# A change to a kernel

A Trainium2 kernel in raw Bass. Each change is traced through the code before it is run; then its result is given, and at the end why.

## The inputs

From the reference program:

~~~python
kernel_name = 'mk_gnn_preln_d4_gnn_r16_35f5d2'
~~~

The reference program's inputs, by name, type and shape:

~~~text
x: float32 [6250, 64]
src: int32 [200000]
dst: int32 [200000]
edge_weight1: float32 [200000, 1]
L1_gnn_W1: float32 [64, 32]
L1_gnn_a_src1: float32 [32]
L1_gnn_a_dst1: float32 [32]
L1_gnn_b1: float32 [32]
L1_gnn_W2: float32 [32, 64]
L1_gnn_a_src2: float32 [64]
L1_gnn_a_dst2: float32 [64]
L1_gnn_b2: float32 [64]
L2_gnn_weight: float32 [64, 64]
L2_gnn_att: float32 [128]
L2_gnn_bias: float32 [64]
L3_gnn_W1: float32 [129, 128]
L3_gnn_b1: float32 [128]
L3_gnn_W2: float32 [257, 64]
L3_gnn_b2: float32 [64]
~~~

## The kernel

This version passes the check below. Parts that the changes do not touch are left out, as marked.

~~~python
import concourse.bass as bass
from concourse import mybir
from contextlib import ExitStack
N = 6250
E = 200000
D = 64
BLK = 128
NB = -(-N // BLK)
NP = NB * BLK
CHUNKS = 7
CB = NB // CHUNKS
CW = CB * BLK
HALF = CW // 2
NH = 2 * CHUNKS
GRP = 7
NGRP = NB // GRP
TQ = -(-HALF // BLK)
LAP = TQ * BLK - HALF
WIN = 16
NWIN = NP // WIN
HT = 16
TILES = -(-E // (BLK * HT)) * HT
G = -(-TILES // BLK)
FULL = (E // BLK) // BLK
KEY = 64
A0 = 25
A1 = NB - A0
BQ = NWIN // 4
SUB = 8
SUBS = BLK // SUB
ST = 3
CAP = ST * BLK
PACK = 512
WS = 7
SS = 4
WH = HALF // WIN
UNIT = 0.25
LN_EPS = 1e-5
DEN_EPS = 1e-16
NORM_EPS = 1e-12
SLOPE = 0.2
# ... lines 42 to 45 left out
ALU = mybir.AluOpType
LINK = mybir.dt.uint8
ACT = mybir.ActivationFunctionType
AX = mybir.AxisListType
def gnn_kernel(nc, ap, out):
    ctx = ExitStack()
    with ctx:
        def sb(name, shape, dt):
            return ctx.enter_context(nc.sbuf_tensor("sb_" + name, shape, dt))
        def sem(name):
            return ctx.enter_context(nc.semaphore(name))
        counts = nc.dram_tensor("counts", (NH + 1, BLK, NB, HALF), fp16, kind="Internal").ap()
        linked = nc.dram_tensor("linked", (NP + HALF, NP), LINK, kind="Internal").ap()
        bounds_dram = nc.dram_tensor("bounds_dram", (2, NWIN), i32, kind="Internal").ap()
        records = nc.dram_tensor("records", (TILES * BLK + PACK, 2), fp32, kind="Internal").ap()
        starts_dram = nc.dram_tensor("starts_dram", (2 * NWIN,), i32, kind="Internal").ap()
        X = sb("X", [BLK, NB, D], fp32)
        ident = sb("ident", [BLK, BLK], fp32)
        ident16 = sb("ident16", [BLK, BLK], fp16)
        unit16 = sb("unit16", [BLK, BLK], fp16)
        unscale = sb("unscale", [D + 1, D + 1], fp32)
        zero16 = sb("zero16", [BLK, BLK], fp16)
        iota_f = sb("iota_f", [BLK, BLK], fp32)
        iota_b = sb("iota_b", [BLK, BLK], fp16)
        zero_b = sb("zero_b", [BLK, 4 * NB], bf16)
        ones = sb("ones", [BLK, BLK], fp32)
        fold = sb("fold", [BLK, D + 1], fp32)
        part = sb("part", [BLK, 1], fp32)
        out_deg = sb("out_deg", [BLK, NB], fp32)
        ea_sum = sb("ea_sum", [BLK, NB], fp32)
        deg = sb("deg", [BLK, NB], fp32)
        sub_rows = sb("sub_rows", [BLK, 2, SUBS], fp32)
        misfit = sb("misfit", [BLK, 4], fp32)
        ARENA = 184 * 1024
        arena = sb("arena", [BLK, ARENA // 4], fp32)
        def view(offset, shape, dt):
            size = 1 if dt == LINK else 2 if dt in (fp16, bf16) else 4
            for s in shape[1:]:
                size *= s
            words = -(-size // 4)
            assert offset % 4 == 0 and offset + 4 * words <= ARENA, (offset, shape)
            v = arena[0:shape[0], offset // 4:offset // 4 + words]
            if dt != fp32:
                v = v.bitcast(dt)
            if len(shape) == 3:
                v = v[:, 0:shape[1] * shape[2]].rearrange("p (a b) -> p a b", a=shape[1])
            if len(shape) == 4:
                v = v[:, 0:shape[1] * shape[2] * shape[3]].rearrange("p (a b c) -> p a b c", a=shape[1], b=shape[2])
            return v, offset + 4 * words
        psum = ctx.enter_context(nc.psum_tensor("psum", [BLK, 8, 512], fp32))
        def banks(first, count):
            return psum[:, first:first + count, :].rearrange("p k n -> p (k n)")
        SL = 4
        stage, o = view(0, [BLK, 2, NB * HALF], fp16)
# ... lines 100 to 209 left out
        def phase_end(eng, k):
            eng.drain().then_inc(phase_done, 1)
            eng.wait_ge(phase_done, 5 * k)
        def phase_reached(eng):
            eng.drain().then_inc(phase_done, 1)
        block = ctx.enter_context(nc.Block())
        halves16 = unit16[:].rearrange("p (t n) -> p t n", t=2)
        def part_at(i, q):
            return i * (2 * BLK - LAP) + BLK if q else i * (2 * BLK)
        def ap1(v):
            return v.rearrange("p o n -> p (o n)")
        CS = 4
        LS = 7
        HIN, o = view(0, [BLK, NB, D], fp32)
        AGG, o = view(o, [BLK, NB * (D + 1)], fp32)
        at = o
        H12, o = view(o, [BLK, NB, 2 * D], bf16)
        H3, o = view(o, [BLK, NB, D + 1], bf16)
        HF, _ = view(at, [BLK, NB * (D + 1)], fp32)
        cnt, at = view(o, [BLK, CS, GRP * CW], fp16)
# ... lines 230 to 232 left out
        at = o
        ROW2, o = view(o, [BLK, NP], fp32)
        junk, _ = view(at, [BLK, NP], fp16)
        US, _ = view(at, [BLK, NB, 2 * D], fp32)
        DE, _ = view(at - 4 * NP, [BLK, NB, 2], fp32)
        XC, at = view(at - 4 * NP, [BLK, NB, D], fp32)
        SQ, at = view(at, [BLK, NB, D], fp32)
        GI, _ = view(o + 2 * CW * 4, [BLK, NB, D], fp32)
        YE, o = view(o, [BLK, 5, CW], fp32)
        PW, o = view(o, [BLK, 4, CW], fp32)
        TA, o = view(o, [BLK, CW], fp32)
        TB, o = view(o, [BLK, CW], fp32)
        TD = YE[:, 0, :]
        DET = YE[0:2, 1, :]
        MA, MB = ROW1[:, CW:2 * CW], ROW1[:, 2 * CW:3 * CW]
# ... lines 248 to 255 left out
        low = sb("low", [BLK, 1], fp32)
# ... lines 257 to 259 left out
        row = {k: sb("row_" + k, [BLK, n], fp32) for k, n in
               (('L1_gnn_b1', 32), ('L1_gnn_b2', D), ('L2_gnn_bias', D), ('L3_gnn_b2', D), ('we2', D))}
# ... lines 262 to 281 left out
        cnt_in = [sem("cnt_in%d" % g) for g in range(NGRP)]
        cnt_free = sem("cnt_free")
# ... lines 284 to 287 left out
        agg_done = sem("agg_done")
        agg_kept = sem("agg_kept")
        agg_turned = sem("agg_turned")
# ... lines 291 to 303 left out
        TURN = 4
        ROWS = CHUNKS * NB
        def load_counts(sp, L):
            with sp.Fori(0, CHUNKS) as c:
                for g in range(NGRP):
                    before = g - CS if g >= CS else g - NGRP + (CS if g + CS < NGRP else 0)
                    sp.wait_ge(cnt_free, c * NGRP + (L * ROWS // GRP + CS + 1 + before))
                    to = cnt[:, g % CS, :].rearrange("p (a t d) -> p a t d", a=GRP, t=2)
                    for t in range(2):
                        sp.dma_start(to[:, :, t, :], counts[bass.ds(c * 2 + (t + 1), 1), :, g * GRP:(g + 1) * GRP, :].rearrange("o b a d -> b (o a) d")
                                     ).then_inc(cnt_in[g], 16)
        def slot(r, slots):
            return slots if r == NB - 1 else r % slots
        def counts_of(g, j):
            return cnt[:, g % CS, j * CW:(j + 1) * CW]
        @block.sync
        def _(sp):
# ... lines 321 to 372 left out
            with sp.If(fast == 1):
                with sp.Fori(0, NWIN // WS) as i:
                    for s in range(WS):
                        sp.wait_ge(rel_ready, i * WS + s + 1)
                        packed = sp.value_load(starts[0:1, bass.ds(i * 2 * WS + 2 * s, 1)], min_val=0, max_val=(TILES * BLK - CAP) * PACK)
                        for k in range(2):
                            first = packed // PACK + packed % PACK if k else packed // PACK
                            sp.dma_start(rec[:, s, k, :], records[bass.ds(first, CAP), :].rearrange("(p t) c -> p (t c)", p=BLK)).then_inc(rec_in[s], 16)
            with sp.If(fast == 0):
                with sp.Fori(0, NH) as h:
# ... lines 383 to 431 left out
        def _(pool):
# ... lines 433 to 453 left out
            def self_loops(h):
                pool.wait_ge(stage_full, h + 1)
                odd = h % 2
                for k in range(3):
                    blk_at = (h // 2) * CB + odd * 4 + k
                    at = stage[:, bass.ds(odd, 1), bass.ds(blk_at * HALF + odd * (BLK // 2) + k * BLK, BLK)]
                    nc.gpsimd.tensor_tensor(ap1(at), ap1(at), unit16[:], ALU.add)
                at = stage[:, bass.ds(odd, 1), bass.ds(((h // 2) * CB + 3) * HALF + 3 * BLK - odd * 3 * BLK, BLK // 2)]
                nc.gpsimd.tensor_tensor(ap1(at), ap1(at), ap1(halves16[:, bass.ds(odd, 1), :]), ALU.add)
                pool.drain().then_inc(stage_ready, 1)
            fast = pool.value_load(starts[0:1, 2 * NWIN:2 * NWIN + 1], min_val=0, max_val=1)
            with pool.If(fast == 1):
# ... lines 466 to 468 left out
                def keys_of(w, s, i, whole):
                    pool.wait_ge(rec_in[s], i * 128 + 32 * (whole + 1))
                    pool.wait_ge(keys_ready, w + 1)
                    both = rec[:, s, :, :].rearrange("p k (t c) -> p (k t) c", c=2)
                    nc.gpsimd.tensor_tensor(key_rel[:, s, :], both[:, :, 0], neg_key[:, bass.ds(w, 1)].broadcast_to([BLK, 2 * ST]), ALU.add)
                    nc.gpsimd.tensor_copy(src_rel[:, s, :], both[:, :, 1]).then_inc(rel_ready, 1)
                AHEAD = 6
# ... lines 476 to 491 left out
        def _(dve):
            def root(k):
                dve.drain().then_inc(root_in, 1)
                dve.wait_ge(root_out, k)
                nc.vector.reciprocal(stat[1][:], stat[1][:])
                dve.drain()
            def per_node(v, width=D):
                return v[:].unsqueeze(2).broadcast_to([BLK, NB, width])
            def per_feature(v, width=D):
                return v[:].unsqueeze(1).broadcast_to([BLK, NB, width])
            def layernorm_relu(k, XC=XC, SQ=SQ, HIN=HIN):
                nc.vector.tensor_reduce(stat[0][:], X[:], AX.X, ALU.add)
                dve.drain()
                nc.vector.tensor_scalar(stat[0][:], stat[0][:], 1.0 / D, None, ALU.mult)
                dve.drain()
                nc.vector.tensor_tensor(XC[:], X[:], per_node(stat[0]), ALU.subtract)
                dve.drain()
                nc.vector.tensor_tensor(SQ[:], XC[:], XC[:], ALU.mult)
                dve.drain()
                nc.vector.tensor_reduce(stat[2][:], SQ[:], AX.X, ALU.add)
                dve.drain()
                nc.vector.tensor_scalar(stat[2][:], stat[2][:], 1.0 / D, LN_EPS, ALU.mult, ALU.add)
                root(k)
                nc.vector.tensor_tensor(HIN[:], XC[:], per_node(stat[1]), ALU.mult)
                dve.drain()
                nc.vector.tensor_scalar(HIN[:], HIN[:], 0.0, None, ALU.max)
                dve.drain()
            def split_features(HIN=HIN, XC=XC, H12=H12, H3=H3):
                nc.vector.tensor_copy(H12[:, :, 0:D], HIN[:])
                nc.vector.memset(H3[:, :, D:D + 1], 1.0)
                dve.drain()
                nc.vector.tensor_tensor(XC[:], HIN[:], H12[:, :, 0:D], ALU.subtract)
                dve.drain()
                nc.vector.tensor_copy(H12[:, :, D:2 * D], XC[:])
                dve.drain()
                nc.vector.tensor_tensor(H3[:, :, 0:D], XC[:], H12[:, :, D:2 * D], ALU.subtract)
            def l0_features(HIN, XC, SQ, H12, H3):
                layernorm_relu(1, XC, SQ, HIN)
                nc.vector.tensor_copy(stat[2][:], out_deg[:])
                root(2)
                nc.vector.tensor_tensor(HIN[:], HIN[:], per_node(stat[1]), ALU.mult)
                dve.drain()
                split_features(HIN, XC, H12, H3)
            dve.wait_ge(iotas_done, 1)
            nc.vector.tensor_copy(iota_b[:], iota_f[:])
            nc.vector.tensor_scalar(ident[:], iota_f[:], part[:, 0:1], None, ALU.is_equal)
            dve.drain()
            nc.vector.tensor_copy(ident16[:], ident[:])
            nc.vector.tensor_scalar(unit16[:], ident[:], UNIT, None, ALU.mult)
            nc.vector.tensor_scalar(unscale[:], ident[0:D + 1, 0:D + 1], 1.0 / UNIT, None, ALU.mult)
            nc.vector.memset(fold[:], 0.0)
            dve.drain()
            nc.vector.tensor_tensor(fold[:, 0:D], ident[:, 0:D], ident[:, D:2 * D], ALU.add)
            dve.drain()
            nc.vector.tensor_scalar(fold[:, 0:D], fold[:, 0:D], 1.0 / UNIT, None, ALU.mult)
            nc.vector.tensor_scalar(sub_rows[:, 1, :], iota_f[:, 0:SUBS], float(SUB), None, ALU.mult)
            dve.drain()
            nc.vector.tensor_scalar(sub_rows[:, 0, :], sub_rows[:, 1, :], part[:, 0:1], 0.0, ALU.subtract, ALU.is_gt)
            dve.drain()
            nc.vector.tensor_scalar(sub_rows[:, 1, :], sub_rows[:, 1, :], part[:, 0:1], float(-SUB), ALU.subtract, ALU.is_gt)
            dve.drain()
            nc.vector.tensor_tensor(sub_rows[:, 1, :], sub_rows[:, 1, :], sub_rows[:, 0, :], ALU.subtract)
            dve.wait_ge(edges_in, 12 * 16)
            nc.vector.tensor_copy(raw[:, 3, :], dst_i[:])
            nc.vector.tensor_single_scalar(tmp_i[:], src_i[:], 7, ALU.arith_shift_right)
            dve.drain()
            nc.vector.tensor_copy(raw[:, 2, :], tmp_i[:])
            dve.drain()
# ... lines 560 to 563 left out
            dst3 = raw[:, 3, :].rearrange("p (g e) -> p g e", g=G)
            nc.vector.tensor_reduce(tile_lo[:], dst3, AX.X, ALU.min)
            nc.vector.tensor_reduce(tile_hi[:], dst3, AX.X, ALU.max)
            nc.vector.memset(hilo[:], 0.0)
            dve.drain()
# ... lines 569 to 708 left out
                                                    key_iota.rearrange("p a d -> p (a d)"), key_t[:, bass.ds(i * 2 + t, 1)],
                                                    neg_key[:, bass.ds(w, 1)], ALU.subtract, ALU.is_equal)
                            last = nc.vector.tensor_scalar(ap1(hot_src[:, bass.ds(v % SL, 1), t * BLK:(t + 1) * BLK]), iota_b[:],
                                                    srcb_t[:, bass.ds(i * 2 + t, 1)], None, ALU.is_equal)
                        last.then_inc(keys_ready, 1)
                        dve.reg_add(visits, visits, 1)
            phase_end(dve, 4)
            def count_sums(n):
                with dve.Fori(0, CHUNKS) as c:
                    dve.wait_ge(agg_turned, c + n)
                    dve.wait_ge(agg_done, c + (n + 1))
                    nc.vector.tensor_copy(TB[0:D + 1, :].rearrange("p (t d) -> p t d", t=2), psum[0:D + 1, 2:4, 0:HALF]).then_inc(agg_kept, 1)
            AGG3 = AGG[:, 0:NB * (D + 1)].rearrange("p (a f) -> p a f", a=NB)
            for (_, fo, _, a_both, a_rows, _, _, _) in att:
                nc.vector.tensor_scalar(a_rows[:], ones[0:fo, :], a_both[:, 0:1], None, ALU.mult)
            with dve.If(fast == 0):
                l0_features(HIN, XC, SQ, H12, H3)
            with dve.If(fast == 1):
                nc.vector.tensor_tensor(HIN[:], L12[:, :, 0:D], L12[:, :, D:2 * D], ALU.add)
                dve.drain()
                nc.vector.tensor_tensor(HIN[:], HIN[:], L3p[:, :, 0:D], ALU.add)
            phase_end(dve, 5)
            with dve.If(fast == 0):
                count_sums(0)
            phase_end(dve, 6)
            nc.vector.tensor_copy(deg[:], AGG3[:, :, D])
            nc.vector.tensor_tensor(XC[:], AGG3[:, :, 0:D], HIN[:], ALU.subtract)
            dve.drain()
            nc.vector.tensor_scalar(stat[2][:], deg[:], -1.0, 1.0, ALU.add, ALU.max)
            root(3)
            nc.vector.tensor_tensor(XC[:], XC[:], per_node(stat[1]), ALU.mult)
# ... lines 740 to 743 left out
            for l, (ki, fo, W, a_both, a_rows, _, _, _) in enumerate(att):
# ... lines 745 to 794 left out
                def exponent(r, c):
                    nc.vector.scalar_tensor_tensor(YE[:, slot(r, 4), :], ROW1[:, bass.ds(c * CW, CW)], sj8[:, r:r + 1],
                                                   ROW2[:, bass.ds(c * CW, CW)], ALU.add, ALU.max).then_inc(y_ready, 1)
                def chunk(c, last):
                    for r in range(NB):
                        if r + 2 < NB or not last:
                            if r >= 2 and r + 2 != NB - 1:
                                back = 2 if r + 2 < NB else 3
                                dve.wait_ge(p_ready, c * NB + (l * ROWS + r + 1 - back))
                            exponent((r + 2) % NB, c + (r + 2) // NB)
                        g, j = divmod(r, GRP)
                        if j == 0:
                            dve.wait_ge(cnt_in[g], c * 32 + 32 * ((1 + l) * CHUNKS + 1))
                        dve.wait_ge(e_ready, c * NB + (l * ROWS + r + 1))
                        if r < NB - 1:
                            dve.wait_ge(p_used, c * NB + (l * ROWS + (r if r < 3 else r + 1)))
                        nc.vector.scalar_tensor_tensor(PW[:, slot(r, 3), :], YE[:, slot(r, 4), :], 1.0, counts_of(g, j),
                                                       ALU.min, ALU.mult).then_inc(p_ready, 1)
                        if j == GRP - 1:
                            dve.drain().then_inc(cnt_free, 1)
                exponent(0, 0)
                exponent(1, 0)
# ... lines 817 to 821 left out
                XO = XC[:, :, 0:fo]
# ... lines 823 to 828 left out
                if l == 0:
                    nc.vector.tensor_tensor(XO, XO, per_feature(row['L1_gnn_b1'], fo), ALU.add)
                    dve.drain()
                    nc.vector.tensor_scalar(HIN[:, :, 0:fo], XO, 0.0, None, ALU.max)
                    dve.drain()
                if l == 1:
# ... lines 835 to 839 left out
                if l == 2:
# ... lines 841 to 846 left out
                    dve.wait_ge(root_out, 6)
                    nc.vector.tensor_scalar(stat[1][:], stat[1][:], NORM_EPS, None, ALU.max)
                    dve.drain()
                    nc.vector.reciprocal(stat[1][:], stat[1][:])
                    dve.drain()
                    nc.vector.tensor_tensor(XO, XO, per_node(stat[1]), ALU.mult)
                    dve.drain()
                    nc.vector.tensor_tensor(X[:], X[:], XO, ALU.add)
                    dve.drain()
                    layernorm_relu(7)
            split_features()
            phase_end(dve, 19)
            count_sums(4 * CHUNKS)
            phase_end(dve, 20)
            nc.vector.tensor_tensor(US[:, :, 0:D], HIN[:], per_node(deg), ALU.mult)
            nc.vector.tensor_copy(US[:, :, D:2 * D], AGG3[:, :, 0:D])
            nc.vector.tensor_copy(DE[:, :, 0], deg[:])
            nc.vector.tensor_copy(DE[:, :, 1], ea_sum[:])
            dve.drain().then_inc(mlp_copied, 1)
            def degrees_out(c):
                dve.wait_ge(mlp_turned, c + 1)
                nc.vector.tensor_copy(DET, banks(2, 2)[0:2, 0:CW]).then_inc(mlp_kept, 1)
            def dense_out(c):
                dve.wait_ge(mlp_out2, c + 1)
                both = banks(4, 2)[:, 0:CW].rearrange("p (a f) -> p a f", a=CB)
                nc.vector.tensor_copy(GI[:, bass.ds(c * CB, CB), :], both[:, :, 0:D])
                nc.vector.tensor_copy(HIN[:, bass.ds(c * CB, CB), :], both[:, :, D:2 * D])
                dve.drain().then_inc(mlp_stored, 1)
            degrees_out(0)
            with dve.Fori(0, CHUNKS - 1) as c:
                dve.wait_ge(mlp_out, c + 1)
                degrees_out(c + 1)
                dense_out(c)
            dense_out(CHUNKS - 1)
            split_features()
            phase_end(dve, 21)
            count_sums(5 * CHUNKS)
            phase_end(dve, 22)
            nc.vector.tensor_tensor(GI[:], GI[:], per_feature(row['L3_gnn_b2']), ALU.add)
            nc.vector.tensor_copy(XC[:], per_feature(row['we2']))
            dve.drain()
            nc.vector.tensor_tensor(GI[:], GI[:], per_node(deg), ALU.mult)
            nc.vector.tensor_tensor(XC[:], XC[:], per_node(ea_sum), ALU.mult)
            dve.drain()
            nc.vector.tensor_tensor(GI[:], GI[:], AGG3[:, :, 0:D], ALU.add)
            dve.drain()
            nc.vector.tensor_tensor(GI[:], GI[:], XC[:], ALU.add)
            dve.drain()
            nc.vector.tensor_scalar(GI[:], GI[:], 0.0, None, ALU.max)
            dve.drain()
            nc.vector.tensor_reduce(stat[0][:], GI[:], AX.X, ALU.max)
            dve.drain()
            nc.vector.tensor_tensor(GI[:], GI[:], per_node(stat[0]), ALU.subtract)
            dve.drain().then_inc(root_in, 1)
            dve.wait_ge(root_out, 8)
            nc.vector.tensor_reduce(stat[2][:], SQ[:], AX.X, ALU.add)
            dve.drain().then_inc(root_in, 1)
            dve.wait_ge(root_out, 9)
            nc.vector.tensor_tensor(GI[:], GI[:], per_node(stat[1]), ALU.subtract)
            dve.drain()
            nc.vector.tensor_tensor(X[:], X[:], GI[:], ALU.add)
            phase_end(dve, 23)
        @block.tensor
        def _(pe):
# ... lines 911 to 955 left out
                def chunk_back():
                    for b in range(CB):
                        to = psum[:, 6, b * (D + 1):(b + 1) * (D + 1)]
                        nc.tensor.matmul(to, LA[:, b * BLK:(b + 1) * BLK], fold[:], start=True, stop=False)
                        last = nc.tensor.matmul(to, LB[0:D + 1, b * BLK:(b + 1) * BLK], unscale[:], start=False, stop=True)
                    last.then_inc(chunk_turned, 1)
# ... lines 962 to 1002 left out
            with pe.If(fast == 0):
# ... lines 1004 to 1009 left out
                def turn(slot, at, r, n):
                    pe.wait_ge(turned_kept, n + 1)
                    for j in range(GRP):
                        last = nc.tensor.matmul(banks(4, 2)[:, j * BLK:(j + 1) * BLK],
                                                ap1(stage[:, bass.ds(slot, 1), bass.ds((r * GRP + j) * HALF + at, BLK)]),
                                                ident16[:], start=True, stop=True)
                    last.then_inc(turned, 1)
                with pe.Fori(0, NH) as h:
                    with pe.Fori(0, 2) as pair:
                        for odd in range(2):
                            q = pair * 2 + odd
                            with pe.Fori(0, GRP) as r:
# ... lines 1022 to 1025 left out
                                buf = (q + r) % 2
                                def bank(k, n0, n1, buf=buf):
                                    return ap1(psum[:, bass.ds(buf * 2 + k, 1), n0:n1])
                                for k in range(2):
# ... lines 1030 to 1053 left out
            phase_end(pe, 4)
            def count_sums(L, kept):
                def turn_back():
                    for b in range(CB):
                        to = psum[:, 4, b * (D + 1):(b + 1) * (D + 1)]
                        nc.tensor.matmul(to, TA[:, b * BLK:(b + 1) * BLK], fold[:], start=True, stop=False)
                        last = nc.tensor.matmul(to, TB[0:D + 1, b * BLK:(b + 1) * BLK], unscale[:], start=False, stop=True)
                    last.then_inc(agg_turned, 1)
                def chunk(c, first):
                    for g in range(NGRP):
                        pe.wait_ge(cnt_in[g], c * 32 + 32 * (L * CHUNKS + 1))
                        for j in range(GRP):
                            r = g * GRP + j
                            for k, part_of in enumerate((H12[:, r, :], H3[:, r, :])):
                                for t in range(2):
                                    to = psum[:, 2 * k + t, 0:HALF] if k == 0 else psum[0:D + 1, 2 * k + t, 0:HALF]
                                    last = nc.tensor.matmul(to, part_of, counts_of(g, j)[:, t * HALF:(t + 1) * HALF],
                                                            start=(r == 0), stop=(r == NB - 1))
                        if g < NGRP - 1:
                            last.then_inc(cnt_free, 1)
                        if g == 0 and not first:
                            turn_back()
                    last.then_inc(agg_done, 1)
                    pe.wait_ge(agg_kept, c * 2 + (kept + 2))
                    pe.sem_inc(cnt_free, 1)
                chunk(0, True)
                with pe.Fori(1, CHUNKS) as c:
                    chunk(c, False)
                turn_back()
            phase_end(pe, 5)
            with pe.If(fast == 0):
                count_sums(0, 0)
            phase_end(pe, 6)
            for l, (ki, fo, W, a_both, a_rows, _, _, _) in enumerate(att):
                n = l * CHUNKS + 1
                def turn_input(c):
                    pe.wait_ge(input_placed, c * 2 + (2 * n - 1))
                    for b in range(CB):
                        last = nc.tensor.matmul(banks(0, 2)[0:ki, b * BLK:(b + 1) * BLK], TA[:, b * ki:(b + 1) * ki], ident[:],
                                                start=True, stop=True)
                    last.then_inc(input_turned, 1)
                def features(c):
                    pe.wait_ge(input_placed, c * 2 + 2 * n)
                    for b in range(CB):
                        nc.tensor.matmul(psum[:, 2, b * fo:(b + 1) * fo], TB[0:ki, b * BLK:(b + 1) * BLK], W[:], start=True, stop=True)
                    for t in range(2):
                        last = nc.tensor.matmul(psum[0:fo, 3 + t, 0:HALF], W[:], TB[0:ki, t * HALF:(t + 1) * HALF], start=True, stop=True)
                    last.then_inc(feats_done, 1)
                def scores(c):
                    pe.wait_ge(feats_kept, c * 2 + 2 * n)
                    pe.wait_ge(scores_kept, c + n)
                    for t in range(2):
                        nc.tensor.matmul(psum[:, 5 + t, 0:HALF], a_rows[:], YE[0:fo, 0, t * HALF:(t + 1) * HALF], start=True, stop=True)
                    for b in range(CB):
                        last = nc.tensor.matmul(psum[:, 7, 2 * b:2 * b + 2], YE[0:fo, 0, b * BLK:(b + 1) * BLK], a_both[:], start=True, stop=True)
                    last.then_inc(scores_done, 1)
                if l == 0:
                    pe.sem_inc(scores_kept, 1)
                turn_input(0)
                with pe.Fori(0, CHUNKS - 1) as c:
# ... lines 1114 to 1131 left out
                if l == 0:
                    pe.sem_inc(p_used, 3)
                def turn_back():
                    for b in range(CB):
                        last = nc.tensor.matmul(psum[:, 4, b * (fo + 1):(b + 1) * (fo + 1)], TA[0:fo + 1, b * BLK:(b + 1) * BLK],
                                                ident[0:fo + 1, 0:fo + 1], start=True, stop=True)
                    last.then_inc(agg_turned, 1)
                def chunk(c, first):
                    for r in range(NB):
                        pe.wait_ge(p_ready, c * NB + (l * ROWS + r + 1))
                        for t in range(2):
                            last = nc.tensor.matmul(psum[0:fo + 1, t, 0:HALF], HF[:, r * (fo + 1):(r + 1) * (fo + 1)],
                                                    PW[:, slot(r, 3), t * HALF:(t + 1) * HALF], start=(r == 0), stop=(r == NB - 1))
                        last.then_inc(p_used, 1)
                        if r == TURN and not first:
                            turn_back()
                    pe.drain().then_inc(agg_done, 1)
                    pe.wait_ge(agg_kept, c + (2 * CHUNKS + l * CHUNKS + 1))
                chunk(0, True)
                with pe.Fori(1, CHUNKS) as c:
                    chunk(c, False)
                turn_back()
                phase_end(pe, 10 + 4 * l)
            phase_end(pe, 19)
            count_sums(4, CHUNKS * 5)
            phase_end(pe, 20)
            pe.sem_inc(mlp_stored, 1)
            def turn_input(c):
                pe.wait_ge(mlp_copied, c + 2)
                for b in range(CB):
                    nc.tensor.transpose(banks(0, 2)[:, b * BLK:(b + 1) * BLK], MA[:, b * BLK:(b + 1) * BLK], ident[:])
                    last = nc.tensor.transpose(banks(2, 2)[0:2, b * BLK:(b + 1) * BLK], TD[:, b * 2:b * 2 + 2], ident[:])
                last.then_inc(mlp_turned, 1)
            def first_layer(c):
                pe.wait_ge(mlp_kept, c * 2 + 2)
                pe.wait_ge(mlp_stored, c + 1)
                for b in range(CB):
                    to = banks(4, 2)[:, b * BLK:(b + 1) * BLK]
                    nc.tensor.matmul(to, TB[:, b * BLK:(b + 1) * BLK], W3a[:], start=True, stop=False)
                    last = nc.tensor.matmul(to, DET[:, b * BLK:(b + 1) * BLK], W3b[:], start=False, stop=True)
                last.then_inc(mlp_out, 1)
            def second_layer(c):
                pe.wait_ge(mlp_relu, c + 1)
                for b in range(CB):
                    last = nc.tensor.transpose(banks(6, 2)[:, b * BLK:(b + 1) * BLK], TA[:, b * BLK:(b + 1) * BLK], ident[:])
                last.then_inc(mlp_turned2, 1)
                pe.wait_ge(mlp_kept2, c + 1)
                for b in range(CB):
                    last = nc.tensor.matmul(banks(4, 2)[:, b * BLK:(b + 1) * BLK], MB[:, b * BLK:(b + 1) * BLK],
                                            W4[:].rearrange("k t f -> k (t f)"), start=True, stop=True)
                last.then_inc(mlp_out2, 1)
            turn_input(0)
            with pe.Fori(0, CHUNKS - 1) as c:
                first_layer(c)
                turn_input(c + 1)
                second_layer(c)
            first_layer(CHUNKS - 1)
            second_layer(CHUNKS - 1)
            phase_end(pe, 21)
            count_sums(5, CHUNKS * 7)
            phase_end(pe, 22)
            phase_end(pe, 23)
        @block.scalar
        def _(act):
            def root(k):
                act.wait_ge(root_in, k)
                nc.scalar.activation(stat[1][:], stat[2][:], ACT.Sqrt).then_inc(root_out, 1)
            phase_end(act, 1)
            with act.Fori(0, G) as g:
                nc.scalar.copy(grp[:], raw[:, :, bass.ds(g * BLK, BLK)]).then_inc(group_copied, 1)
                act.wait_ge(group_turned, g + 1)
                nc.scalar.copy(et[:, :, bass.ds(g * BLK, BLK)], psum[:, 0, :].rearrange("p (k n) -> p k n", k=4)).then_inc(group_kept, 1)
                nc.scalar.copy(ea_rest[:, bass.ds(g * BLK, BLK)], psum[:, 1, 0:BLK]).then_inc(group_kept, 1)
            phase_end(act, 2)
            phase_end(act, 3)
            PIECE_AT = (3, 8, 11, 15, 18)
            PIECE = NB // 4 * HALF
            fast = act.value_load(starts[0:1, 2 * NWIN:2 * NWIN + 1], min_val=0, max_val=1)
            with act.If(fast == 1):
                root(1)
                root(2)
                act.wait_ge(l0_ready, 1)
                act.sem_inc(counts_stored, 80)
                for q in range(2):
                    act.sem_inc(linked_stored[q], 16)
                def half_sums(odd, h):
                    act.wait_ge(half_summed, h + 1)
                    nc.scalar.copy(LA[:, odd * HALF:(odd + 1) * HALF], psum[:, 6, 0:HALF])
                    nc.scalar.copy(LB[0:D + 1, odd * HALF:(odd + 1) * HALF], psum[0:D + 1, 7, 0:HALF]).then_inc(half_out, 1)
                def chunk_sums(c):
                    act.wait_ge(chunk_turned, c + 1)
                    wide = CB * (D + 1)
                    to = LAGG[:, bass.ds(c * wide, wide)] if not isinstance(c, int) else LAGG[:, c * wide:(c + 1) * wide]
                    nc.scalar.copy(to, psum[:, 6, 0:wide]).then_inc(chunk_out, 1)
                def keep_part(k, n):
                    act.wait_ge(turn_done, n + (SS + 1))
                    r = k % GRP
                    nc.scalar.activation(linked_sb[:, k // GRP % 2, r * CW:(r + 1) * CW], banks(4, 2)[:, 0:CW], ACT.Sign).then_inc(turned_kept, 1)
                def store_linked(k, h):
                    pair, q = divmod(k // GRP, 2)
                    act.drain()
                    if q == 1:
                        act.wait_ge(linked_stored[0], (h * 2 + pair) * 16 + 32)
                    act.dma_start(linked[bass.ds(h * HALF + part_at(pair, q), BLK), :], linked_sb[:, q, :]).then_inc(linked_stored[q], 16)
                def store_piece(slot, p, h):
                    n0, n1 = p * PIECE, (p + 1) * PIECE if p < 4 else NB * HALF
                    act.dma_start(counts[bass.ds(h, 1)].rearrange("o b a d -> b (o a d)")[:, n0:n1], stage[:, slot, n0:n1]).then_inc(counts_stored, 16)
                with act.Fori(0, CHUNKS) as c:
                    for odd in range(2):
# ... lines 1241 to 1268 left out
                for k in range(WH):
                    if k % GRP == 0:
                        act.wait_ge(linked_stored[k // GRP % 2], (NH * 2 + k // GRP // 2 + 1) * 16)
                    keep_part(k, NWIN + k)
                    if k % GRP == GRP - 1:
# ... lines 1274 to 1279 left out
            with act.If(fast == 0):
                act.sem_inc(stage_free, 2)
                act.sem_inc(linked_free, 6)
                with act.Fori(0, NH) as h:
                    act.wait_ge(stage_free, h + 1)
                    with act.Fori(0, 4) as q:
                        act.wait_ge(linked_free, h * 4 + q + 1)
                        with act.Fori(0, GRP) as r:
                            w = h * 28 + q * 7 + r
                            act.wait_ge(window_done, w + 1)
                            buf = (q + r) % 2
                            to = ap1(stage[:, bass.ds(h % 2, 1), :]).rearrange("p (a d) -> p a d", a=NB)
                            to = to[:, :, bass.ds((q * 7 + r) * WIN, WIN)]
                            nc.scalar.activation(to[:, 0:A0, :], ap1(psum[:, bass.ds(buf * 2, 1), 0:A0 * WIN]).rearrange("p (a d) -> p a d", a=A0),
                                                     ACT.Copy, scale=UNIT)
                            nc.scalar.activation(to[:, A0:NB, :], ap1(psum[:, bass.ds(buf * 2 + 1, 1), 0:A1 * WIN]).rearrange("p (a d) -> p a d", a=A1),
                                                     ACT.Copy, scale=UNIT
                                           ).then_inc(window_free, 1)
                            act.wait_ge(turned, w + 1)
                            nc.scalar.activation(ap1(linked_sb[:, bass.ds(q % 2, 1), bass.ds(r * CW, CW)]), banks(4, 2)[:, 0:CW],
                                                 ACT.Sign).then_inc(turned_kept, 1)
                        act.drain().then_inc(linked_full, 1)
                    act.drain().then_inc(stage_full, 1)
                with act.Fori(0, 4) as q:
                    act.wait_ge(linked_free, NH * 4 + q + 1)
                    with act.Fori(0, GRP) as r:
                        act.wait_ge(turned, NWIN + q * 7 + r + 1)
                        nc.scalar.activation(ap1(linked_sb[:, bass.ds(q % 2, 1), bass.ds(r * CW, CW)]), banks(4, 2)[:, 0:CW],
                                             ACT.Sign).then_inc(turned_kept, 1)
                    act.drain().then_inc(linked_full, 1)
            phase_end(act, 4)
            def count_sums(n):
                def parts_out(c):
                    act.wait_ge(agg_done, c + (n + 1))
                    nc.scalar.copy(TA[:].rearrange("p (t d) -> p t d", t=2), psum[:, 0:2, 0:HALF]).then_inc(agg_kept, 1)
                def sums_out(c):
                    act.wait_ge(agg_turned, c + (n + 1))
                    nc.scalar.copy(AGG[:, bass.ds(c * CB * (D + 1), CB * (D + 1))], psum[:, 4, 0:CB * (D + 1)])
                parts_out(0)
                with act.Fori(0, CHUNKS - 1) as c:
                    sums_out(c)
                    parts_out(c + 1)
                sums_out(CHUNKS - 1)
            with act.If(fast == 0):
                root(1)
                root(2)
            with act.If(fast == 1):
                nc.scalar.copy(AGG[:], LAGG[:, CB * (D + 1):(CHUNKS + 1) * CB * (D + 1)])
            phase_end(act, 5)
            with act.If(fast == 0):
                count_sums(0)
            phase_end(act, 6)
            root(3)
            root(4)
            for l, (ki, fo, W, a_both, a_rows, _, _, _) in enumerate(att):
                act.wait_ge(input_ready, l + 1)
                n = l * CHUNKS + 1
                def place_input(c):
                    nc.scalar.copy(TA[:, 0:CB * ki].rearrange("p (a f) -> p a f", a=CB), HIN[:, bass.ds(c * CB, CB), 0:ki]).then_inc(input_placed, 1)
                def turned_out(c):
                    act.wait_ge(input_turned, c + n)
                    nc.scalar.copy(TB[0:ki, :], banks(0, 2)[0:ki, 0:CW]).then_inc(input_placed, 1)
                def features_out(c):
                    act.wait_ge(feats_done, c + n)
                    nc.scalar.copy(YE[0:fo, 0, :].rearrange("p (t d) -> p t d", t=2), psum[0:fo, 3:5, 0:HALF]).then_inc(feats_kept, 1)
                place_input(0)
                turned_out(0)
# ... lines 1347 to 1362 left out
                def sums_out(c):
                    act.wait_ge(agg_turned, c + (CHUNKS + l * CHUNKS + 1))
                    nc.scalar.copy(AGG[:, bass.ds(c * CB * (fo + 1), CB * (fo + 1))], psum[:, 4, 0:CB * (fo + 1)])
                def parts_out(c):
                    act.wait_ge(agg_done, c + (CHUNKS + l * CHUNKS + 1))
                    nc.scalar.copy(TA[0:fo + 1, :].rearrange("p (t d) -> p t d", t=2), psum[0:fo + 1, 0:2, 0:HALF]).then_inc(agg_kept, 1)
                def chunk(c, first):
                    for r in range(NB):
                        act.wait_ge(y_ready, c * NB + (l * ROWS + r + 1))
                        y = YE[:, slot(r, 4), :]
                        nc.scalar.activation(y, y, ACT.Exp, bias=sj2[:, r:r + 1]).then_inc(e_ready, 1)
                        if r == 1 and not first:
                            parts_out(c - 1)
                        if r == TURN + 4 and not first:
                            sums_out(c - 1)
                chunk(0, True)
                with act.Fori(1, CHUNKS) as c:
                    chunk(c, False)
                parts_out(CHUNKS - 1)
                sums_out(CHUNKS - 1)
                phase_end(act, 10 + 4 * l)
                if l == 1:
                    root(5)
                if l == 2:
                    root(6)
                    root(7)
            phase_end(act, 19)
            count_sums(CHUNKS * 4)
            phase_end(act, 20)
            act.wait_ge(mlp_copied, 1)
            def place_dense(c):
                nc.scalar.copy(TD[:, 0:2 * CB].rearrange("p (a f) -> p a f", a=CB), DE[:, bass.ds(c * CB, CB), :])
                nc.scalar.copy(MA.rearrange("p (a f) -> p a f", a=CB), US[:, bass.ds(c * CB, CB), :]).then_inc(mlp_copied, 1)
            def turned_in(c):
                act.wait_ge(mlp_turned, c + 1)
                nc.scalar.copy(TB[:], banks(0, 2)[:, 0:CW]).then_inc(mlp_kept, 1)
            def relu_out(c):
                act.wait_ge(mlp_out, c + 1)
                nc.scalar.activation(TA[:], banks(4, 2)[:, 0:CW], ACT.Relu).then_inc(mlp_relu, 1)
            def turned_mid(c):
                act.wait_ge(mlp_turned2, c + 1)
                nc.scalar.copy(MB, banks(6, 2)[:, 0:CW]).then_inc(mlp_kept2, 1)
            place_dense(0)
            turned_in(0)
            with act.Fori(0, CHUNKS - 1) as c:
                place_dense(c + 1)
                relu_out(c)
                turned_in(c + 1)
                turned_mid(c)
            relu_out(CHUNKS - 1)
            turned_mid(CHUNKS - 1)
            phase_end(act, 21)
            count_sums(CHUNKS * 5)
            phase_end(act, 22)
            act.wait_ge(root_in, 8)
            nc.scalar.activation(SQ[:], GI[:], ACT.Exp).then_inc(root_out, 1)
            act.wait_ge(root_in, 9)
            nc.scalar.activation(stat[1][:], stat[2][:], ACT.Ln).then_inc(root_out, 1)
            phase_end(act, 23)
_INS = ['x', 'src', 'dst', 'edge_weight1', 'L1_gnn_W1', 'L1_gnn_a_src1', 'L1_gnn_a_dst1', 'L1_gnn_b1', 'L1_gnn_W2',
        'L1_gnn_a_src2', 'L1_gnn_a_dst2', 'L1_gnn_b2', 'L2_gnn_weight', 'L2_gnn_att', 'L2_gnn_bias', 'L3_gnn_W1',
        'L3_gnn_b1', 'L3_gnn_W2', 'L3_gnn_b2']
def kernel(**inputs):
    import numpy as _np
    import concourse.bacc as _bacc
    from concourse import mybir as _mybir
    from concourse.bass_utils import run_bass_kernel_spmd as _run
    nc = _bacc.Bacc("TRN2", target_bir_lowering=False, num_devices=1)
    arrays, aps = {}, {}
    for name in _INS:
        a = _np.ascontiguousarray(inputs[name])
        arrays["in_" + name] = a
        aps[name] = nc.dram_tensor("in_" + name, a.shape, _mybir.dt.from_np(a.dtype), kind="ExternalInput").ap()
    out = nc.dram_tensor("out_0", (N, D), _mybir.dt.from_np(_np.dtype("float32")), kind="ExternalOutput").ap()
# ... lines 1437 to 1440 left out
~~~

## The check

Each version is built for the chip and then run in the instruction-level simulator with its race detector on. The run must end, and the outputs must be finite and agree with the reference within bounds. A version can fail by a data race, a semaphore race, a deadlock, NaN or inf, wrong values, a read of memory that it has not written, or a refusal by the build. The simulator fills memory that was never written with NaN and refuses most reads of bytes that still belong to an earlier tile. The race detector takes semaphore waits and drains, with what follows from them, as order. Queue order serves between TensorE's matmuls and transposes, except in the row-tile case below; on another engine it does not order a compute instruction's write after an earlier compute instruction's read, whatever the distance. It also counts as data races, when nothing orders them, two engines on one PSUM bank and 32-partition quadrant, reads included; two matmuls from different row tiles of one tiling mode into one bank and quadrant; and two Pool instructions in which different Q7 cores both read or both write the same 16 partitions, the cores being counted from each operand's start partition. A wait on an engine's compute instruction covers its earlier compute instructions. Most reads of SBUF or PSUM bytes last written under another tensor's name are refused, padding included.

## Change 1, to the kernel above

~~~diff
--- before.py
+++ after.py
@@ -70,13 +70,14 @@
         zero_b = sb("zero_b", [BLK, 4 * NB], bf16)
         ones = sb("ones", [BLK, BLK], fp32)
         fold = sb("fold", [BLK, D + 1], fp32)
+        unfold = sb("unfold", [BLK, 2, D], fp32)
         part = sb("part", [BLK, 1], fp32)
         out_deg = sb("out_deg", [BLK, NB], fp32)
         ea_sum = sb("ea_sum", [BLK, NB], fp32)
         deg = sb("deg", [BLK, NB], fp32)
         sub_rows = sb("sub_rows", [BLK, 2, SUBS], fp32)
         misfit = sb("misfit", [BLK, 4], fp32)
-        ARENA = 184 * 1024
+        ARENA = 183 * 1024
         arena = sb("arena", [BLK, ARENA // 4], fp32)
         def view(offset, shape, dt):
             size = 1 if dt == LINK else 2 if dt in (fp16, bf16) else 4
@@ -544,6 +545,10 @@
             nc.vector.tensor_tensor(fold[:, 0:D], ident[:, 0:D], ident[:, D:2 * D], ALU.add)
             dve.drain()
             nc.vector.tensor_scalar(fold[:, 0:D], fold[:, 0:D], 1.0 / UNIT, None, ALU.mult)
+            nc.vector.memset(unfold[:], 0.0)
+            dve.drain()
+            for t in range(2):
+                nc.vector.tensor_copy(unfold[t * D:(t + 1) * D, t, :], fold[t * D:(t + 1) * D, 0:D])
             nc.vector.tensor_scalar(sub_rows[:, 1, :], iota_f[:, 0:SUBS], float(SUB), None, ALU.mult)
             dve.drain()
             nc.vector.tensor_scalar(sub_rows[:, 0, :], sub_rows[:, 1, :], part[:, 0:1], 0.0, ALU.subtract, ALU.is_gt)
@@ -718,7 +723,13 @@
                     dve.wait_ge(agg_turned, c + n)
                     dve.wait_ge(agg_done, c + (n + 1))
                     nc.vector.tensor_copy(TB[0:D + 1, :].rearrange("p (t d) -> p t d", t=2), psum[0:D + 1, 2:4, 0:HALF]).then_inc(agg_kept, 1)
+            def feature_sums(n):
+                with dve.Fori(0, CHUNKS) as c:
+                    dve.wait_ge(agg_turned, c + n)
+                    dve.wait_ge(agg_done, c + (n + 1))
+                    nc.vector.tensor_copy(TB[:, 0:HALF], psum[:, 2, 0:HALF]).then_inc(agg_kept, 1)
             AGG3 = AGG[:, 0:NB * (D + 1)].rearrange("p (a f) -> p a f", a=NB)
+            AGGD = AGG[:, 0:NB * D].rearrange("p (a f) -> p a f", a=NB)
             for (_, fo, _, a_both, a_rows, _, _, _) in att:
                 nc.vector.tensor_scalar(a_rows[:], ones[0:fo, :], a_both[:, 0:1], None, ALU.mult)
             with dve.If(fast == 0):
@@ -856,10 +867,10 @@
                     layernorm_relu(7)
             split_features()
             phase_end(dve, 19)
-            count_sums(4 * CHUNKS)
+            feature_sums(4 * CHUNKS)
             phase_end(dve, 20)
             nc.vector.tensor_tensor(US[:, :, 0:D], HIN[:], per_node(deg), ALU.mult)
-            nc.vector.tensor_copy(US[:, :, D:2 * D], AGG3[:, :, 0:D])
+            nc.vector.tensor_copy(US[:, :, D:2 * D], AGGD)
             nc.vector.tensor_copy(DE[:, :, 0], deg[:])
             nc.vector.tensor_copy(DE[:, :, 1], ea_sum[:])
             dve.drain().then_inc(mlp_copied, 1)
@@ -880,7 +891,7 @@
             dense_out(CHUNKS - 1)
             split_features()
             phase_end(dve, 21)
-            count_sums(5 * CHUNKS)
+            feature_sums(5 * CHUNKS)
             phase_end(dve, 22)
             nc.vector.tensor_tensor(GI[:], GI[:], per_feature(row['L3_gnn_b2']), ALU.add)
             nc.vector.tensor_copy(XC[:], per_feature(row['we2']))
@@ -888,7 +899,7 @@
             nc.vector.tensor_tensor(GI[:], GI[:], per_node(deg), ALU.mult)
             nc.vector.tensor_tensor(XC[:], XC[:], per_node(ea_sum), ALU.mult)
             dve.drain()
-            nc.vector.tensor_tensor(GI[:], GI[:], AGG3[:, :, 0:D], ALU.add)
+            nc.vector.tensor_tensor(GI[:], GI[:], AGGD, ALU.add)
             dve.drain()
             nc.vector.tensor_tensor(GI[:], GI[:], XC[:], ALU.add)
             dve.drain()
@@ -1080,6 +1091,40 @@
                 with pe.Fori(1, CHUNKS) as c:
                     chunk(c, False)
                 turn_back()
+            def feature_sums(L, kept):
+                low, high = (0, D), (D, 2 * D)
+                def turn_back():
+                    for b in range(CB):
+                        to = psum[:, 4, b * D:(b + 1) * D]
+                        nc.tensor.matmul(to, TA[:, b * BLK:(b + 1) * BLK], fold[:, 0:D], start=True, stop=False)
+                        for t in range(2):
+                            n0, n1 = max(b * BLK, t * HALF), min((b + 1) * BLK, (t + 1) * HALF)
+                            if n0 < n1:
+                                last = nc.tensor.matmul(psum[n0 - b * BLK:n1 - b * BLK, 4, b * D:(b + 1) * D], TB[:, n0 - t * HALF:n1 - t * HALF],
+                                                        unfold[:, t, :], start=False, stop=True)
+                    last.then_inc(agg_turned, 1)
+                def chunk(c, first):
+                    for g in range(NGRP):
+                        pe.wait_ge(cnt_in[g], c * 32 + 32 * (L * CHUNKS + 1))
+                        for j in range(GRP):
+                            r = g * GRP + j
+                            for t in range(2):
+                                nc.tensor.matmul(psum[:, t, 0:HALF], H12[:, r, :], counts_of(g, j)[:, t * HALF:(t + 1) * HALF],
+                                                 start=(r == 0), stop=(r == NB - 1))
+                            for t, (p0, p1) in enumerate((low, high)):
+                                last = nc.tensor.matmul(psum[p0:p1, 2, 0:HALF], H3[:, r, 0:D], counts_of(g, j)[:, t * HALF:(t + 1) * HALF],
+                                                        start=(r == 0), stop=(r == NB - 1))
+                        if g < NGRP - 1:
+                            last.then_inc(cnt_free, 1)
+                        if g == 0 and not first:
+                            turn_back()
+                    last.then_inc(agg_done, 1)
+                    pe.wait_ge(agg_kept, c * 2 + (kept + 2))
+                    pe.sem_inc(cnt_free, 1)
+                chunk(0, True)
+                with pe.Fori(1, CHUNKS) as c:
+                    chunk(c, False)
+                turn_back()
             phase_end(pe, 5)
             with pe.If(fast == 0):
                 count_sums(0, 0)
@@ -1153,7 +1198,7 @@
                 turn_back()
                 phase_end(pe, 10 + 4 * l)
             phase_end(pe, 19)
-            count_sums(4, CHUNKS * 5)
+            feature_sums(4, CHUNKS * 5)
             phase_end(pe, 20)
             pe.sem_inc(mlp_stored, 1)
             def turn_input(c):
@@ -1188,7 +1233,7 @@
             first_layer(CHUNKS - 1)
             second_layer(CHUNKS - 1)
             phase_end(pe, 21)
-            count_sums(5, CHUNKS * 7)
+            feature_sums(5, CHUNKS * 7)
             phase_end(pe, 22)
             phase_end(pe, 23)
         @block.scalar
@@ -1308,13 +1353,13 @@
                                              ACT.Sign).then_inc(turned_kept, 1)
                     act.drain().then_inc(linked_full, 1)
             phase_end(act, 4)
-            def count_sums(n):
+            def count_sums(n, width=D + 1):
                 def parts_out(c):
                     act.wait_ge(agg_done, c + (n + 1))
                     nc.scalar.copy(TA[:].rearrange("p (t d) -> p t d", t=2), psum[:, 0:2, 0:HALF]).then_inc(agg_kept, 1)
                 def sums_out(c):
                     act.wait_ge(agg_turned, c + (n + 1))
-                    nc.scalar.copy(AGG[:, bass.ds(c * CB * (D + 1), CB * (D + 1))], psum[:, 4, 0:CB * (D + 1)])
+                    nc.scalar.copy(AGG[:, bass.ds(c * CB * width, CB * width)], psum[:, 4, 0:CB * width])
                 parts_out(0)
                 with act.Fori(0, CHUNKS - 1) as c:
                     sums_out(c)
@@ -1387,7 +1432,7 @@
                     root(6)
                     root(7)
             phase_end(act, 19)
-            count_sums(CHUNKS * 4)
+            count_sums(CHUNKS * 4, D)
             phase_end(act, 20)
             act.wait_ge(mlp_copied, 1)
             def place_dense(c):
@@ -1412,7 +1457,7 @@
             relu_out(CHUNKS - 1)
             turned_mid(CHUNKS - 1)
             phase_end(act, 21)
-            count_sums(CHUNKS * 5)
+            count_sums(CHUNKS * 5, D)
             phase_end(act, 22)
             act.wait_ge(root_in, 8)
             nc.scalar.activation(SQ[:], GI[:], ACT.Exp).then_inc(root_out, 1)
~~~

### Trace

1. Hunks in order.
- New tensor `unfold`, [128, 2, 64] fp32, 512 bytes per partition.
- `ARENA` shrinks from 184 KiB to 183 KiB; touches the `assert` in `view`.
- DVE setup: `memset(unfold)`, a drain, two copies from `fold` quadrants into `unfold`.
- DVE `feature_sums`: copies bank 2 into `TB[:, 0:HALF]`; `agg_turned`, `agg_done`, `agg_kept`. New view `AGGD` [128, 49, 64].
- DVE calls at phases 19 and 21 switch to `feature_sums`; two `AGG3` reads become `AGGD`.
- PE `feature_sums`: banks 0, 1, 2, 4; `TA`, `TB`, `fold`, `unfold`; `cnt_in`, `cnt_free`, `agg_*`.
- PE calls switch to `feature_sums`.
- ACT `count_sums` gains `width`; the last two calls pass 64.

2. Constants: NB = 49, CB = 7, CW = 896, HALF = 448, NGRP = 7, D = 64.

3. Space. Does SBUF overflow? It gains 512 bytes and loses 1024, a net fall. Does a view exceed 187392 bytes? The printed layer views: HIN 12544, AGG 12740, H12 12544, H3 6370 rounded to 6372, reaching 44200. `cnt` is 4 × 6272 × 2 = 50176, reaching 94376. ROW2 25088, YE 17920, PW 14336, TA and TB 7168 add 64512. Lines 230 to 232, holding ROW1, and lines 100 to 209 are left out, so the total cannot be formed. `stage` alone is 87808. The printed lines show no overflow, and this stays an open risk.

4. `unfold` setup. `fold[:, 0:D]` is scaled by `tensor_scalar`, then `memset(unfold)`, then `dve.drain()`. The drain orders both writes before the copies. Copy t=0 reads partitions 0:64, copy t=1 partitions 64:128; input and output start on the same partition, one SBUF input each. The next `tensor_scalar` touches `sub_rows` only and is followed by a drain; PE first reads `unfold` after several `phase_end` barriers. Values: `fold[p, f]` = 4 at f = p mod 64, so `unfold[p, 0, f]` = 4 for p = f < 64 and `unfold[p, 1, f]` = 4 for p = f + 64, zero elsewhere. Every byte is written by the memset.

5. PE `chunk`, bank 2. At r = 0, `psum[0:64, 2, 0:HALF]` gets `start=True`, then `psum[64:128, 2, 0:HALF]` gets `start=True`. Does the second start clear the first group's bits? The Trainium skill, PSUM — Partial Sum Buffer, states that a first matmul clears the bank only on the quadrants it writes, and groups in different quadrants of one bank are independent. The first covers quadrants 0 and 1, the second 2 and 3. Both have K = 128 from partition 0, so one row tile; output starts 0 and 64 are legal column positions. Operands are bf16 stationary [128, 64] and fp16 moving [128, 448]; 448 ≤ 512. All 128 partitions of bank 2 are written before DVE reads them.

6. Semaphore counts. PE increments are unchanged per chunk: six `cnt_free` on matmuls, one `agg_done`, one `sem_inc`, one `agg_turned`. For kept = 35, c = 0 waits `agg_kept` ≥ 37, c = 6 waits ≥ 49; the next call has kept = 49 and waits ≥ 51. ACT and DVE each still add one per chunk. Earlier total: 14 + 3 × 7 = 35, in agreement. DVE n = 28: c = 0 waits `agg_turned` ≥ 28 and `agg_done` ≥ 29; c = 3 waits 31 and 32; c = 6 waits 34 and 35. No count moves.

7. DVE and ACT on PSUM. DVE reads bank 2 after `agg_done`; ACT reads banks 0, 1 and 4. No bank is shared between them. PE rewrites bank 2 in chunk c + 1 only after `pe.wait_ge(agg_kept, ...)`. DVE overwrites `TB` for chunk c after `agg_turned` ≥ c + n, raised by the `turn_back` that read chunk c − 1. Bank 4 is rewritten by `turn_back` inside chunk c + 1, after `agg_kept` of chunk c; ACT's `parts_out(c)` follows `sums_out(c − 1)` on its queue and its increment covers that earlier read. Closed by that wait.

8. `turn_back` ranges. TB row p < 64 holds feature p of nodes 0..447; row 64 + f holds feature f of nodes 448..895.
- b = 0: t = 0 gives n0 = 0, n1 = 128, output 0:128, `TB[:, 0:128]`; t = 1 gives 448 > 128, skipped.
- b = 3: t = 0 gives 384..448, output 0:64, `TB[:, 384:448]`; t = 1 gives 448..512, output 64:128, `TB[:, 0:64]`.
- b = 6: t = 0 gives 768 > 448, skipped; t = 1 gives 768..896, `TB[:, 320:448]`.
All columns read lie in 0:448, which DVE wrote on all 128 partitions under the arena's name. The zero half of `unfold` multiplies finite sums of the other half, giving zero. `last` is set in every b.

9. Accumulation in bank 4. For each b the `start=True` matmul writes all 128 partitions of columns 64b..64b + 64, clears the bank's bits and sets those of its columns. The following matmuls add. Groups run one after another, so clearing for b + 1 touches only bits of finished groups, whose data stay. At b = 3 the two 64-partition adds both find their bits set. Do they collide? They start at row 0 with K = 128, and write different quadrants. The group at b = 3 carries `stop=True` twice, on disjoint partitions, each part of a full-width start. The same page states that the last flag acts like no flag on hardware; how the builder or simulator treats a stop on half of the partitions, the Trainium skill does not say. By the written-bit rule the sum is right: TA term times 4 folded over both halves, plus the H3 term times 4, equal to the old `unscale` term.

10. Layout of `AGG`. ACT copies `psum[:, 4, 0:448]` to `AGG[:, c·448 : (c+1)·448]`; c = 6 ends at 3136 = 49 × 64. `AGGD` reads 0:3136, node block a = 7c + b at offset 64a, matching. Is the dropped degree column needed? `deg` is copied once after phase 6 from `AGG3[:, :, D]`, still fed by `count_sums(0)` at width 65 or by `LAGG`. After phase 19 the printed lines use only `deg` and `AGGD`. The phase barriers 20 and 22 order ACT's writes before DVE's reads.

11. Neighbours in the MLP phase. `TB[:]` is fully rewritten by `turned_in` before `first_layer` reads it, so the narrower write of `feature_sums` leaves nothing stale in use. `phase_end` 20 and 21 separate the two uses.

12. Weighing. No fault follows from the printed lines. The riskiest new access is the pair of half-partition groups sharing bank 2, together with the split adds at b = 3; they are closed by `low, high = (0, D), (D, 2 * D)`, which keeps each on its own quadrants, and by the full-width `start=True` matmul before the adds. The remaining doubts are the smaller `ARENA` against unprinted views and the double stop. The forecast is a pass.

Verdict before the run: it passes the check (chance of passing: 77 in 100).

### Result

The version passed the check. It also gave the right result on a Trainium2 chip.

## Why change 1 passed

A near version failed with a data race:

~~~text
PsumBankConflict: PSUM bank conflict (core 0): PE WRITE(psum) and the earlier PE WRITE(psum) both use PSUM bank 4, partitions 0-31, and nothing orders them: the earlier instruction is PE instruction #13137 and engine PE is only synchronized with PE instructions through #13103. PSUM collision: two Tensor Engine matmuls from different row tiles (stationary operands at SBUF partitions 0 and 64, tiling mode 64x128) write the same PSUM bank quadrant (partitions 0-127 and 0-127) without ordering. The PE array runs different row tiles of one tiling mode concurrently; on trn2 this is NRT error 1004 (PSUM_COLLISION) at 4 or more fp32 columns per matmul and silently wrong sums at 1-2 columns.
[cut]
~~~

From that version to this one:

~~~diff
--- before.py
+++ after.py
@@ -71,4 +71,5 @@
         ones = sb("ones", [BLK, BLK], fp32)
         fold = sb("fold", [BLK, D + 1], fp32)
+        unfold = sb("unfold", [BLK, 2, D], fp32)
         part = sb("part", [BLK, 1], fp32)
         out_deg = sb("out_deg", [BLK, NB], fp32)
@@ -77,5 +78,5 @@
         sub_rows = sb("sub_rows", [BLK, 2, SUBS], fp32)
         misfit = sb("misfit", [BLK, 4], fp32)
-        ARENA = 184 * 1024
+        ARENA = 183 * 1024
         arena = sb("arena", [BLK, ARENA // 4], fp32)
         def view(offset, shape, dt):
@@ -545,4 +546,8 @@
             dve.drain()
             nc.vector.tensor_scalar(fold[:, 0:D], fold[:, 0:D], 1.0 / UNIT, None, ALU.mult)
+            nc.vector.memset(unfold[:], 0.0)
+            dve.drain()
+            for t in range(2):
+                nc.vector.tensor_copy(unfold[t * D:(t + 1) * D, t, :], fold[t * D:(t + 1) * D, 0:D])
             nc.vector.tensor_scalar(sub_rows[:, 1, :], iota_f[:, 0:SUBS], float(SUB), None, ALU.mult)
             dve.drain()
@@ -1093,9 +1098,9 @@
                         to = psum[:, 4, b * D:(b + 1) * D]
                         nc.tensor.matmul(to, TA[:, b * BLK:(b + 1) * BLK], fold[:, 0:D], start=True, stop=False)
-                        for t, (p0, p1) in enumerate((low, high)):
+                        for t in range(2):
                             n0, n1 = max(b * BLK, t * HALF), min((b + 1) * BLK, (t + 1) * HALF)
                             if n0 < n1:
-                                last = nc.tensor.matmul(psum[n0 - b * BLK:n1 - b * BLK, 4, b * D:(b + 1) * D], TB[p0:p1, n0 - t * HALF:n1 - t * HALF],
-                                                        fold[p0:p1, 0:D], start=False, stop=True)
+                                last = nc.tensor.matmul(psum[n0 - b * BLK:n1 - b * BLK, 4, b * D:(b + 1) * D], TB[:, n0 - t * HALF:n1 - t * HALF],
+                                                        unfold[:, t, :], start=False, stop=True)
                     last.then_inc(agg_turned, 1)
                 def chunk(c, first):
~~~

The most fragile place is PE's new `turn_back`, where the sums in `TB` are added into bank 4. `TB` holds nodes 0..447 on partitions 0:64 and nodes 448..895 on partitions 64:128. The near version picked a half by slicing `TB[p0:p1, ...]` and `fold[p0:p1, 0:D]`, so K was 64 and the stationary operand started at partition 0 or 64: two row tiles. The message names this: stationary at partitions 0 and 64, mode 64x128, bank 4, both writing partitions 0-127. Only in blocks other than b = 3 do the adds from `TB` write 128 partitions, so the pair is likely b = 2 (t = 0) and b = 4 (t = 1).

The deciding rule is in the message and in the Trainium skill, PSUM — Partial Sum Buffer: different row tiles of one tiling mode must not write one bank and quadrant unordered.

This version reads `TB[:, n0 - t * HALF:n1 - t * HALF]` against `unfold[:, t, :]`. Every matmul has K = 128 from partition 0, one row tile, so queue order serves. The zeros from `memset(unfold[:], 0.0)` cancel the unwanted half. The old `turn_back` with `TB[0:D + 1, ...]` was protected by always starting at partition 0. The chip run also gave the right result.

The trace in hindsight. Step 9 decided it: the adds into bank 4 "start at row 0 with K = 128". It tested this only for the b = 3 pair and missed that collisions across blocks were the real hazard that `unfold` removes; step 12 ranked bank 2 first instead. One statement is false but harmless: step 4 says the next `tensor_scalar` touches `sub_rows` only, yet it also reads `iota_f`; it touches neither `fold` nor `unfold`. The other steps hold. Step 3 rested on left-out views; the pass settles that the 183 KiB `ARENA` fits. The pass also settles the double `stop=True` at b = 3. Step 6's 35 matches the printed `CHUNKS * 5`; its first 14 `agg_kept` increments are printed for `fast == 0`, seven each from ACT and DVE in `count_sums(0)`, and are not printed for `fast == 1`.

To carry over. When a change packs two halves onto different partitions and adds them into one PSUM bank by matmul, check the start partition and K of every stationary operand across the whole block loop. Slices starting at 0 and 64 are different row tiles and, in one tiling mode and with nothing to order them, collide on a shared bank and quadrant; full-height operands with a zeroed selector stay in one row tile.
